# A change to a kernel

A Trainium2 kernel in Tile. Each change is traced through the code before it is run; then its result is given, and at the end why.

## The inputs

From the reference program:

~~~python
kernel_name = 'mk_gnn_preln_d1_gnn_r8_851e41'
_drawn_inputs = setup_inputs
def setup_inputs(seed: int=0):
    np.random.seed(seed)
    _w = jnp.asarray
    def _rec_inputs():
        import jax
        import jax.numpy as jnp
        _gk = jax.random.key(seed)
        x = -0.000202 + 1 * jax.random.normal(jax.random.fold_in(_gk, 1), (12500, 128), jnp.float32)
        src = jax.random.randint(jax.random.fold_in(_gk, 2), (200000,), 0, 12500, jnp.int32)
        dst = jnp.minimum((12500 * jax.random.uniform(jax.random.fold_in(_gk, 3), (200000,)) ** 2.0).astype(jnp.int32), 99999)
        _o = jnp.argsort(dst, stable=True)
        src = src[_o]
        dst = dst[_o]
        edge_attr_64 = 0.000155561 + 1.00019 * jax.random.normal(jax.random.fold_in(_gk, 11), (200000, 64), jnp.float32)
        return (x, src, dst, edge_attr_64)
    x, src, dst, edge_attr_64 = _rec_inputs()
    def _L0_gnn_setup():
        import jax, jax.numpy as jnp
        import numpy as np
        N_NODES, N_EDGES = (6250, 75000)
        NODE_DIM, EDGE_DIM = (128, 64)
        H, HD = (4, 32)
        key = jax.random.key(seed)
        k = jax.random.split(key, 6)
        node_features = jax.random.normal(k[0], (N_NODES, NODE_DIM), jnp.float32)
        edge_indices = jax.random.randint(k[1], (2, N_EDGES), 0, N_NODES, jnp.int32)
        edge_features = jax.random.normal(k[2], (N_EDGES, EDGE_DIM), jnp.float32)
        W_node = jax.random.normal(k[3], (H * HD, NODE_DIM), jnp.float32) / np.sqrt(NODE_DIM).astype(np.float32)
        W_edge = jax.random.normal(k[4], (H * HD, EDGE_DIM), jnp.float32) / np.sqrt(EDGE_DIM).astype(np.float32)
        a = jax.random.normal(k[5], (H, 3 * HD), jnp.float32)
        return {'node_features': node_features, 'edge_indices': edge_indices, 'edge_features': edge_features, 'W_node': W_node, 'W_edge': W_edge, 'a': a}
    _L0_gnn_all = _L0_gnn_setup()
    _L0_gnn_in = {k: v for k, v in _L0_gnn_all.items() if k in ('W_node', 'W_edge', 'a')}
    del _L0_gnn_all
    return {'x': x, 'src': src, 'dst': dst, 'edge_attr_64': edge_attr_64, 'L0_gnn_W_node': _L0_gnn_in['W_node'], 'L0_gnn_W_edge': _L0_gnn_in['W_edge'], 'L0_gnn_a': _L0_gnn_in['a']}
def setup_inputs(seed=0):
    import zlib
    import numpy as np
    out = dict(_drawn_inputs(seed))
    spreads = {}
    factors = {}
    for name, (base, spread) in spreads.items():
        noise = np.random.default_rng([zlib.crc32(name.encode()), seed]).standard_normal(out[name].shape)
        drawn = base * np.exp(spread * noise) if base else spread * noise
        out[name] = jnp.asarray(drawn.astype(out[name].dtype))
    for name, factor in factors.items():
        out[name] = (out[name] * factor).astype(out[name].dtype)
    return out
~~~

## The kernel

This version passes the check below. Parts that the changes do not touch are left out, as marked.

~~~python
from contextlib import ExitStack
import concourse.bass as bass
import concourse.tile as tile
from concourse import mybir
from concourse.masks import make_identity
from concourse._compat import with_exitstack
F32 = mybir.dt.float32
BF16 = mybir.dt.bfloat16
I32 = mybir.dt.int32
AF = mybir.ActivationFunctionType
OP = mybir.AluOpType
AX = mybir.AxisListType
P = 128
H, HD = 4, 32
HW = HD + 1
D = H * HD
EPS = 1e-5
SLOPE = 0.2
LN2 = 0.6931471805599453
R_CNT, R_SRC, ROW = H * HW, H * HW + 1, H * HW + 5
J = 4
GE = J * P
NE = GE - 1
WIN = 96
SPAN = 80
QG = 4
SBG = 16
PIECES = 3
SIDE = PIECES * H
NODE_T = 9
AT_ONCE = 4
RAW, MORE = 4, 2
QUADS = 8
ROWS_FROM, ROWS_AHEAD = 6, 9
BEHIND_COUNT, BEHIND_SUMS, LOADED = 5, 1, 12
SETS = max(NODE_T, QG * J)
PAD = 1 << 20
def blocks(total, step):
    return [(i, min(step, total - i)) for i in range(0, total, step)]
@with_exitstack
def kernel_body(
    ctx: ExitStack,
    tc: tile.TileContext,
    x: bass.AP,
    src: bass.AP,
    src_by_edge: bass.AP,
    dst: bass.AP,
    dst_by_edge: bass.AP,
    dst_rows: bass.AP,
    dst_ends: bass.AP,
    edge_t: bass.AP,
    w_node: bass.AP,
    w_node_t: bass.AP,
    w_edge2: bass.AP,
    a_cols: bass.AP,
    out: bass.AP,
    N: int,
    E: int,
):
    nc = tc.nc
    NP = x.shape[0]
    G = dst_rows.shape[0]
    NT = NP // P
    assert NT * P == NP >= N + WIN and x.shape[1] == D == P
    consts = ctx.enter_context(tc.tile_pool(name="consts", bufs=1))
    dram = ctx.enter_context(tc.tile_pool(name="dram", bufs=1, space=bass.MemoryType.DRAM))
    table = dram.tile([NP, ROW], F32, name="table")
    side = dram.tile([NP, SIDE], BF16, name="side")
    ident = consts.tile([P, P], F32, name="ident")
    make_identity(nc, ident)
    eps = consts.tile([P, 1], F32, name="eps")
    nc.vector.memset(eps, EPS)
    part = consts.tile([P, 1], F32, name="part")
    nc.gpsimd.iota(part, pattern=[[0, 1]], base=0, channel_multiplier=1,
                   allow_small_or_imprecise_dtypes=True)
    lane = consts.tile([P, SPAN], F32, name="lane")
    nc.gpsimd.iota(lane, pattern=[[1, SPAN]], base=0, channel_multiplier=0,
                   allow_small_or_imprecise_dtypes=True)
    ones = consts.tile([P, P], F32, name="ones")
    nc.vector.memset(ones, 1.0)
    srci = consts.tile([P, G, J], I32, name="srci")
    slot = consts.tile([P, G, J], F32, name="slot")
    node_at = consts.tile([P, G], F32, name="node_at")
    is_last = consts.tile([P, G, J], BF16, name="is_last")
    base_row = consts.tile([1, G], I32, name="base_row")
    base_side = consts.tile([1, G], I32, name="base_side")
    cont = consts.tile([1, G], F32, name="cont")
    thru = consts.tile([1, G], F32, name="thru")
    flag = consts.tile([1, 1], I32, name="flag")
    quads = blocks(G, QG)
    nq = len(quads)
    raw = RAW
# ... lines 93 to 95 left out
    ga_all = consts.tile([P, QUADS, QG, J, ROW], F32, name="ga")
    GA, GATHERED = {}, set()
    whole = lambda g: E - g * NE + 1 >= GE
    by_row = [ROWS_FROM + ROWS_AHEAD - -(k + 1) * P // ((BEHIND_COUNT + BEHIND_SUMS) * QG) for k in range(nq)]
    by_row = [q for q in by_row if q < nq and quads[q][1] == QG and whole(quads[q][0] + QG - 1)]
    is_by_row = lambda q, i, j: q in by_row and (i, j) == (QG - 1, J - 1)
    def gather(q, rows, width, lo, hi):
        g0, m = quads[q]
        ga = GA[q] = ga_all[:, q % QUADS]
        for i in range(lo, hi):
            n = -(-min(E - (g0 + i) * NE + 1, GE) // P)
            if n < J:
                nc.vector.memset(ga[:, i, n:, :], 0.0)
            for j in range(n):
                if is_by_row(q, i, j):
                    continue
                nc.gpsimd.indirect_dma_start(
                    out=ga[:, i, j, 0:width], out_offset=None, in_=rows,
                    in_offset=bass.IndirectOffsetOnAxis(ap=srci[:, g0 + i, j:j + 1], axis=0))
    def held_gather(q, i, rows, width):
        nc.vector.memset(ga_all[0:1, q % QUADS, i, 0, 0:1], 0.0)
        gather(q, rows, width, i, i + 1)
    def together(*steps):
        steps = list(steps)
        while steps:
            steps = [st for st in steps if next(st, steps) is not steps]
    by_tile = lambda d, t0, T: d.rearrange("(p t) c -> p t c", p=P)[:, t0:t0 + T, :]
    with tc.manual_schedule():
# ... lines 124 to 126 left out
        for _ in range(AT_ONCE):
            q, i = early.pop(0)
            gather(q, x, D, i, i + 1)
        n_early = len(early)
        def gather_early():
            q, i = early.pop(0)
            held_gather(q, i, x, D)
        wcat = consts.tile([P, ROW], F32, name="wcat")
        heads_of = lambda t: t[:, 0:H * HW].rearrange("p (h w) -> p h w", w=HW)
        wblk = consts.tile([P, 2 * H], F32, name="wblk")
        with tc.tile_pool(name="prep", bufs=1) as prep, tc.tile_pool(
            name="prep_ps", bufs=1, space=bass.MemoryType.PSUM
        ) as prep_ps:
            wn = prep.tile([P, D], F32, name="wn")
            nc.scalar.dma_start(wn, w_node)
            we = prep.tile([P, P], F32, name="we")
            nc.scalar.dma_start(we, w_edge2)
            ab = prep.tile([P, 3, H], F32, name="ab")
# ... lines 145 to 148 left out
            ws_ps = prep_ps.tile([P, 2, H], F32, name="ws_ps")
            nc.tensor.matmul(ws_ps, wn, ab[:, 0:2, :], start=True, stop=True)
            we_ps = prep_ps.tile([P, H], F32, name="we_ps")
# ... lines 152 to 158 left out
        def statistics(pool, rows, T):
            assert nc.vector.BN_STATS_DIM == 6
            stats = pool.tile([P, SETS, 6], F32, name="stats")
            for t in range(T):
                nc.vector.bn_stats(stats[:, t, :], rows[:, t, :])
                if t % 3 == 2 or t == T - 1:
                    yield
            two = stats[:, :T, :].rearrange("p t (o k) -> p t o k", k=3)
            both = pool.tile([P, SETS, 2], F32, name="both")
            nc.vector.tensor_tensor(both[:, :T, :], two[:, :, 0, 1:3], two[:, :, 1, 1:3], op=OP.add)
            apart = pool.tile([P, SETS], F32, name="apart")
            nc.vector.tensor_tensor(apart[:, :T], two[:, :, 0, 1], two[:, :, 1, 1], op=OP.subtract)
            nc.vector.scalar_tensor_tensor(apart[:, :T], apart[:, :T], D / 4, apart[:, :T],
                                           op0=OP.mult, op1=OP.mult)
            nc.vector.tensor_tensor(apart[:, :T], apart[:, :T], both[:, :T, 1], op=OP.add)
            rstd = pool.tile([P, SETS], F32, name="rstd")
            nc.scalar.activation(rstd[:, :T], apart[:, :T], AF.Sqrt, bias=eps, scale=1 / D)
            nc.vector.reciprocal(rstd[:, :T], rstd[:, :T])
            shift = pool.tile([P, SETS], F32, name="shift")
            nc.vector.scalar_tensor_tensor(shift[:, :T], both[:, :T, 0], -0.5, rstd[:, :T],
                                           op0=OP.mult, op1=OP.mult)
            return rstd, shift
        def scaled(to, rows, T, rstd, shift):
            for t in range(T):
                nc.scalar.activation(to[:, t, :], rows[:, t, :], AF.Relu,
                                     bias=shift[:, t:t + 1], scale=rstd[:, t:t + 1])
                if t % 3 == 2 or t == T - 1:
                    yield
        RAWS = {}
        def gathered_inputs(q):
            return GA[q][:, :raws(q)].rearrange("p g j r -> p (g j) r")[:, :, 0:D]
        def raw_statistics(pool, q):
            RAWS[q] = yield from statistics(pool, gathered_inputs(q), raws(q) * J)
        def raw_scaled(q):
            rows = gathered_inputs(q)
            yield from scaled(rows, rows, raws(q) * J, *RAWS.pop(q))
        def several(n, *steps):
            k = 0
            for st in steps:
                for _ in st:
                    k += 1
                    if k % n == 0:
                        yield
        def converted(q, psum, turn_pool, copy):
            ga = GA[q]
            m = raws(q)
            made = []
            def turned_over(i):
                hT_ps = psum.tile([P, 512], F32, name="acc")
                hT_ps = hT_ps.rearrange("p (j e) -> p j e", j=J)
                for j in range(J):
                    nc.tensor.transpose(hT_ps[:, j, :], ga[:, i, j, 0:D], ident)
                hT = turn_pool.tile([P, J, P], F32, name="hT_e", bufs=2)
                copy(hT, hT_ps)
                made.append(hT)
            turned_over(0)
            for i in range(m):
# ... lines 216 to 218 left out
                for k in range(J // 2):
                    row_ps = psum.tile([P, 512], F32, name="acc")
                    row_ps = row_ps.rearrange("p (j e) -> p j e", j=2)
                    for j in range(2):
                        nc.tensor.matmul(row_ps[:, j, :ROW], made[i][:, 2 * k + j, :],
                                         wcat, start=True, stop=True)
                    nc.scalar.copy(ga[:, i, 2 * k:2 * k + 2, :], row_ps[:, :, :ROW])
            rows = ga[:, :m].rearrange("p g j r -> p (g j) r")
            nc.scalar.copy(
                rows[:, :, 0:H * HW].rearrange("p t (h w) -> p t h w", w=HW)[:, :, :, HD],
                ones[:, 0:1].unsqueeze(2).to_broadcast([P, m * J, H]))
            nc.scalar.copy(rows[:, :, R_CNT], ones[:, 0:m * J])
            yield
        stay = ctx.enter_context(tc.tile_pool(name="stay", bufs=1))
        raw_pool = ctx.enter_context(tc.tile_pool(name="raw", bufs=2))
        load = ctx.enter_context(tc.tile_pool(name="load", bufs=3))
        EA, DB, PW = {}, {}, {}
        first = stay.tile([1, G], F32, name="first")
        last = stay.tile([1, G], F32, name="last")
        def fetch_features(q):
            g0, m = quads[q]
            ea = EA[q] = load.tile([P, QG, 2, P], F32, name="ea")
            nc.sync.dma_start(ea[:, :m], edge_t[:, g0:g0 + m])
        def fetch_targets(q):
            g0, m = quads[q]
            db = DB[q] = load.tile([SPAN, QG, GE], I32, name="db", bufs=2)
            nc.sync.dma_start(db[:, :m, :], dst.rearrange("(g e) -> g e", e=GE)[g0:g0 + m]
                              .unsqueeze(0).to_broadcast([SPAN, m, GE]))
        with tc.tile_pool(name="node", bufs=2) as node, tc.tile_pool(
            name="node_ps", bufs=2, space=bass.MemoryType.PSUM
        ) as node_ps, tc.tile_pool(name="index", bufs=1) as index, tc.tile_pool(
            name="index_ps", bufs=1, space=bass.MemoryType.PSUM
        ) as index_ps:
            di = index.tile([P, G, J], I32, name="di")
            ends_i = index.tile([1, 2, G], I32, name="ends_i")
# ... lines 254 to 256 left out
            def indexed():
                own = index.tile([1, G], F32, name="own")
# ... lines 259 to 272 left out
                for k, of in enumerate((first, last)):
                    w = index_ps.tile([P, G], F32, name=f"wide{k}")
                    nc.tensor.matmul(w, ones[0:1, :], of, start=True, stop=True)
                    wide_ps.append(w)
                yield
                nc.vector.tensor_scalar(node_at, wide_ps[0], part, None, op0=OP.add)
                yield
                nc.vector.tensor_tensor(slot, di, wide_ps[0].unsqueeze(2).to_broadcast([P, G, J]),
# ... lines 281 to 285 left out
                yield
                nc.vector.tensor_scalar(slot[0:1, :, 0], cont, -1.0, None, op0=OP.add)
                nc.vector.tensor_copy(is_last[0:1, :, 0], thru)
                yield
# ... lines 290 to 293 left out
            XT, HN, MV = {}, {}, {}
            tgt = node.tile([P, NT, H], F32, name="tgt", bufs=1)
            def load_nodes(b):
                if b < len(sets):
                    t0, T = sets[b]
                    XT[b] = node.tile([P, NODE_T, D], F32, name="xt", bufs=5)
                    nc.sync.dma_start(XT[b][:, :T, :], by_tile(x, t0, T))
            def node_statistics(b):
                if b < len(sets):
                    MV[b] = yield from statistics(node, XT[b], sets[b][1])
            def node_scaled(b):
                if b < len(sets):
                    HN[b] = node.tile([P, NODE_T, D], F32, name="hn", bufs=2)
                    yield from scaled(HN[b], XT.pop(b), sets[b][1], *MV.pop(b))
            waiting = []
            def turn_nodes(b, t1, m, row):
                hT_ps = node_ps.tile([P, 512], F32, name="hT_ps")
                hT_ps = hT_ps[:, 0:3 * P].rearrange("p (t e) -> p t e", e=P)
                for t in range(m):
                    nc.tensor.transpose(hT_ps[:, t, :], HN[b][:, t1 + t, :], ident)
                hT = node.tile([P, 3, P], F32, name="hT")
                nc.vector.tensor_copy(hT[:, :m, :], hT_ps[:, :m, :])
                waiting.append((b, t1, m, hT, row))
            def node_values():
                b, t1, m, hT, row = waiting.pop(0)
                row_ps = node_ps.tile([P, 512], F32, name="row_ps")
                row_ps = row_ps[:, 0:3 * 160].rearrange("p (t r) -> p t r", r=160)
                for t in range(m):
                    nc.tensor.matmul(row_ps[:, t, :ROW], hT[:, t, :], wcat, start=True, stop=True)
                nc.scalar.copy(row[:, t1:t1 + m, :], row_ps[:, :m, :ROW])
                t0, T = sets[b]
                if t1 + m < T:
                    return
                one = row[:, :T, 0:H * HW].rearrange("p t (h w) -> p t h w", w=HW)[:, :, :, HD]
                nc.vector.tensor_copy(tgt[:, t0:t0 + T, :], one)
                nc.vector.memset(one, 1.0)
                nc.vector.memset(row[:, :T, R_CNT:R_CNT + 1], 1.0)
                nc.sync.dma_start(by_tile(table, t0, T), row[:, :T, :])
            def pieces():
                tp = node.tile([P, NT, PIECES, H], BF16, name="tp", bufs=1)
                for k in range(PIECES):
                    nc.vector.tensor_copy(tp[:, :, k, :], tgt)
                    if k < PIECES - 1:
                        nc.vector.tensor_tensor(tgt, tgt, tp[:, :, k, :], op=OP.subtract)
                nc.sync.dma_start(side.rearrange("(p t) c -> p (t c)", p=P),
                                  tp.rearrange("p t k h -> p (t k h)"))
# ... lines 340 to 346 left out
            for b, (t0, T) in enumerate(sets):
# ... lines 348 to 351 left out
                row = node.tile([P, NODE_T, ROW], F32, name="row")
                later = node_statistics(b + 2)
                soon = node_scaled(b + 1)
                for t1, m in blocks(T, 3):
                    turn_nodes(b, t1, m, row)
                    if len(waiting) > 1:
                        node_values()
# ... lines 359 to 372 left out
            together(norm_raw)
    per = SBG // QG
    ends = [2, 2], [3, 3, 2, 2, 2, 2]
    amid = max(nq - sum(ends[0]) - sum(ends[1]), 0)
# ... lines 377 to 382 left out
    with tc.tile_pool(name="work", bufs=2) as work, \
            tc.tile_pool(name="turned", bufs=1) as turned, \
            tc.tile_pool(name="ps", bufs=1, space=bass.MemoryType.PSUM) as ps:
        XW, LG, AT, U, DR = {}, {}, {}, {}, {}
        const_ps = ps.tile([P, SPAN + G + QG * H], F32, name="const_ps")
# ... lines 388 to 391 left out
        tops = consts.tile([1, H, len(supers) + 1], F32, name="tops")
        nc.vector.memset(tops, 0.0)
        def groups(s):
            q0, m = supers[s]
            g0 = quads[q0][0]
            return g0, quads[q0 + m - 1][0] + quads[q0 + m - 1][1] - g0
        U8 = mybir.dt.uint8
        def windows(of, size, g, n, engine=mybir.EngineType.SP):
            return nc.values_load_multi_w_load_instructions(
                of[0:1, g:g + n], engines=[engine], min_val=0, max_val=(N - 1) * size,
                skip_runtime_bounds_check_because="a node's row")[1]
        as_bytes = lambda d: d.bitcast(U8)
        rows_at = lambda d, at, size, n=SPAN: as_bytes(d.rearrange("n c -> (n c)"))[
            bass.ds(at, n * size)].rearrange("(n c) -> n c", c=size)
        due = {"weights": [], "inputs": [], "results": []}
        def issue(*kinds, all_of=False):
            for kind in kinds:
                for _ in range(len(due[kind]) if all_of else min(1, len(due[kind]))):
                    nc.sync.dma_start(*due[kind].pop(0))
        def fetch_windows(q):
            g0, m = quads[q]
            pw = PW[q] = load.tile([SPAN, QG, SIDE], BF16, name="pw")
            at = windows(base_side, 2 * SIDE, g0, m)
            due["weights"] += [(as_bytes(pw[:, i, :]), rows_at(side, at[i], 2 * SIDE))
                               for i in range(m)]
        ROWS = {}
        def fetch_inputs(q):
            g0, m = quads[q]
            xw = XW[q] = work.tile([SPAN, QG, D], F32, name="xw", bufs=4)
            at = ROWS[q] = windows(base_row, 4 * D, g0, m)
            due["inputs"] += [(as_bytes(xw[:, i, :]), rows_at(x, at[i], 4 * D)) for i in range(m)]
        def fetch(q):
            if q not in EA:
                fetch_features(q)
            fetch_windows(q)
            if q not in GATHERED:
                GATHERED.add(q)
                gather(q, table, ROW, raws(q), quads[q][1])
        def fetch_rows(s):
            g0, m = groups(s)
            dr = DR[s] = turned.tile([SBG * H, NE + 2], I32, name="dr", bufs=2)
            nc.sync.dma_start(dr[0:H * m, :],
                              dst_rows[g0:g0 + m, :].unsqueeze(0).to_broadcast([H, m, NE + 2]))
        def open_logits(q):
            if q == supers[of_quad[q]][0]:
                fetch_rows(of_quad[q])
            if q + 2 < nq:
                fetch(q + 2)
            AT[q] = work.tile([SPAN, QG, GE], BF16, name="at")
            LG[q] = ps.tile([P, QG, J, PIECES, H], F32, name="lg")
        def logits(q, i):
            g0, m = quads[q]
            if i >= m:
                return
            ea, db, at, lg = EA[q], DB[q], AT[q], LG[q]
            sw = PW[q][:, i, :]
            nc.vector.tensor_tensor(
                at[:, i, :], node_ps[0:SPAN, g0 + i:g0 + i + 1].to_broadcast([SPAN, GE]),
                db[:, i, :],
                op=OP.is_equal)
            for w in range(2):
                for j in (2 * w, 2 * w + 1):
                    nc.tensor.matmul(lg[:, i, j].rearrange("p k h -> p (k h)"),
                                     at[:, i, j * P:(j + 1) * P], sw,
                                     start=i + j == 0, stop=False, skip_group_check=True)
                nc.tensor.matmul(lg[:, i, 2 * w:2 * w + 2, 0, :], ea[:, i, w, :], wblk,
                                 start=False, stop=True, skip_group_check=True)
        ST = {}
        def add_pieces(q):
            if q not in ST:
                m = quads[q][1]
                st = ST[q] = work.tile([P, QG, J, H], F32, name="st")
                nc.vector.tensor_reduce(st[:, :m], LG[q][:, :m].rearrange("p g j k h -> p g j h k"),
                                        AX.X, OP.add)
        def add_sources(q):
            s = of_quad[q]
            g0, m = quads[q]
            s0, sm = groups(s)
            if s not in U:
                U[s] = turned.tile([P, J, SBG * H], F32, name="U", bufs=2)
            u = U[s][:, :, 0:sm * H].rearrange("p j (h g) -> p g j h", h=H)[:, g0 - s0:g0 - s0 + m]
            add_pieces(q)
            nc.vector.tensor_tensor(u, ST.pop(q)[:, :m], GA[q][:, :m, :, R_SRC:R_SRC + H], op=OP.add)
            for kept in (EA, DB, PW, AT, LG):
                del kept[q]
        class acc_pool:
            @staticmethod
            def tile(shape, dtype, name):
                return ps.tile(shape, dtype, name=name, bufs=3)
        XS = {}
        def run_on(n):
            unread = ps.tile([P, QG, J, PIECES, H], F32, name="lg")
            unread = unread.rearrange("p i j k h -> p (i j k h)")[:, 0:P]
            for _ in range(n):
                nc.tensor.matmul(unread, ident, ones, start=True, stop=True)
        def softmax(s):
            g0, m = groups(s)
            R = m * H
            dr = DR.pop(s)
            kp = turned.tile([SBG * H, GE + 1], F32, name="kp")
            nc.vector.tensor_tensor(kp[:R, 1:GE], dr[:R, 1:NE + 1], dr[:R, 0:NE], op=OP.is_equal)
# ... lines 493 to 497 left out
            flush()
            u = U.pop(s)
            t_ps = ps.tile([SBG * H, GE], F32, name="t_ps")
            for j in range(J):
                nc.tensor.transpose(t_ps[:R, j * P:(j + 1) * P], u[:, j, :R], ident)
            low = turned.tile([P, NE], F32, name="low")
# ... lines 504 to 507 left out
            run = turned.tile([SBG * H, GE], F32, name="run")
            nc.vector.memset(run[:R, 0:1], 0.0)
            run_e = run[:R, 1:GE]
            nc.vector.tensor_tensor_scan(run_e, same, att, initial=0.0, op0=OP.mult, op1=OP.max)
            nc.scalar.copy(low[:R], att)
            ex_ps = ps.tile([P, 2 * J * SBG * H], F32, name="ex_ps", bufs=2)
            other = ex_ps[:, J * SBG * H:]
# ... lines 515 to 517 left out
            ends = turned.tile([1, H, SBG + 1], F32, name="ends")
            nc.vector.tensor_copy(ends[:, :, 0], tops[:, :, s])
            for h in range(H):
                nc.vector.tensor_tensor_scan(ends[:, h, 1:m + 1], thru[:, g0:g0 + m],
                                             row_ps[:, h * m:(h + 1) * m], initial=tops[:, h, s:s + 1],
                                             op0=OP.mult, op1=OP.max)
            nc.vector.tensor_copy(tops[:, :, s + 1], ends[:, :, m])
            into = turned.tile([1, SBG * H], F32, name="into")
            nc.vector.tensor_tensor(into[:, :R].rearrange("o (h g) -> o h g", h=H), ends[:, :, 0:m],
                                    cont[:, g0:g0 + m].unsqueeze(1).to_broadcast([1, H, m]), op=OP.mult)
            col_ps = other[0:R, 0:1]
            nc.tensor.matmul(col_ps, into[:, :R], ones[0:1, 0:1], start=True, stop=True)
            if s == len(supers) - 1:
                run_on(12)
            yield
            col = turned.tile([SBG * H, 1], F32, name="col")
            nc.vector.tensor_copy(col[:R], col_ps)
            nc.vector.tensor_tensor_scan(att, same, att, initial=col[:R], op0=OP.mult, op1=OP.max)
            top = att
            nc.vector.tensor_tensor_scan(top[:, ::-1], same_next[:, ::-1], att[:, ::-1],
                                         initial=0.0, op0=OP.mult, op1=OP.max)
            ex = turned.tile([SBG * H, GE], F32, name="ex")
            nc.vector.memset(ex[:R, 0:1], 0.0)
            nc.vector.tensor_tensor(ex[:R, 1:GE], low[:R], top, op=OP.subtract)
            nc.scalar.activation(ex[:R, 1:GE], ex[:R, 1:GE], AF.Exp)
            if state.pop("held", None):
                divide(*divisions.pop(0))
            fac = turned.tile([SBG * H, 1], F32, name="fac")
            nc.scalar.activation(fac[:R], top[:, 0:1], AF.Exp, bias=col[:R], scale=-1.0)
            nc.vector.scalar_tensor_tensor(run_e, same_next, 0.0, top,
                                           op0=OP.is_equal, op1=OP.mult)
            diag = turned.tile([SBG * H, SBG * H], F32, name="diag")
            nc.vector.tensor_scalar(diag[:R, :R], ident[:R, :R], fac[:R], None, op0=OP.mult)
            yield
            for j in range(J):
                nc.tensor.transpose(ex_ps[:, j * SBG * H:j * SBG * H + R], ex[:R, j * P:(j + 1) * P],
                                    ident[:R, :R])
            other = acc_pool.tile([P, 512], F32, name="acc")
            fac_ps = other[:, 0:R]
            nc.tensor.matmul(fac_ps, ones[:R, :], diag[:R, :R], start=True, stop=True)
            facs = turned.tile([P, SBG * H], F32, name="facs", bufs=2)
            nc.scalar.copy(facs[:, :R], fac_ps)
            top_ps = other[:, 512 - J * SBG * H:].rearrange("p (j r) -> p j r", j=J)[:, :, 0:R]
            for j in range(J):
                nc.tensor.transpose(top_ps[:, j, :], run[:R, j * P:(j + 1) * P], ident[:R, :R])
            if s == len(supers) - 1:
                run_on(2)
            xs = turned.tile([P, J, SBG * (H + 1)], F32, name="xs", bufs=2)
            nc.vector.memset(xs[:, :, 0:m], 1.0)
            nc.scalar.copy(xs[:, :, m:m + R], top_ps)
            XS[s] = ex_ps[:, 0:J * SBG * H].rearrange("p (j r) -> p j r", j=J), xs, facs
            yield
        ROW_TILES = {}
        def loaded_by_row():
            def sources_of(q):
                g = quads[q][0] + QG - 1
                of = work.tile([1, P], I32, name="of")
                nc.sync.dma_start(of, src.rearrange("(o e) -> o e", o=1)[:, (g + 1) * GE - P:(g + 1) * GE])
                return of
            of = sources_of(by_row[0]) if by_row else None
            yield
            for k, q in enumerate(by_row):
                at_row = work.tile([1, P], I32, name="at_row")
                nc.vector.tensor_scalar(at_row, of, float(4 * ROW), None, op0=OP.mult)
                tile_q = work.tile([P, ROW], F32, name="by_row")
                for p in range(P):
                    if p == P // 2 and k + 1 < len(by_row):
                        of = sources_of(by_row[k + 1])
                    if p % LOADED == 0:
                        at = windows(at_row, 4 * ROW, p, min(LOADED, P - p), mybir.EngineType.Activation)
                    nc.scalar.dma_start(as_bytes(tile_q[p:p + 1, :]),
                                        rows_at(table, at[p % LOADED], 4 * ROW, 1))
                    if p == P - 1:
                        ROW_TILES[q] = tile_q
                    yield
        def load_rows(q, n):
            for _ in range(n if q >= ROWS_FROM else 0):
                next(row_steps, None)
        row_steps = loaded_by_row()
        next(row_steps)
        begun, divisions = [], []
        state = {}
        def complete():
            division = divisions.pop(0) if divisions and "held" not in state else None
            if begun:
                complete_group(*begun.pop())
            if division:
                divide(*division)
        def complete_group(q, i, ga, hot, pt, acc, fc):
            g0, m = quads[q]
            g = g0 + i
            if g:
                before = state["before"]
                nc.vector.tensor_tensor(
                    ga[0:1, i, 0, 0:H * HW].rearrange("p (h w) -> p h w", w=HW),
                    before[WIN:WIN + 1, 0:H * HW].rearrange("p (h w) -> p h w", w=HW),
                    fc.unsqueeze(2).to_broadcast([1, H, HW]), op=OP.mult)
                nc.scalar.copy(ga[0:1, i, 0, R_CNT:R_CNT + 1], before[WIN:WIN + 1, R_CNT:R_CNT + 1])
                load_rows(q, BEHIND_COUNT)
            nc.tensor.matmul(acc, hot[:, i, 0, :], ga[:, i, 0, :], start=False, stop=True)
            nc.scalar.copy(pt[:, i, :], acc)
            state["before"] = acc
            load_rows(q, BEHIND_SUMS)
            parts = {nq - 1: (2, 3), nq - 2: (2,), nq - 3: (2,), nq - 4: (2,)}.get(q, ())
            if i + 1 in parts or i == m - 1:
                lo = max([k for k in parts if k <= i], default=0)
                den = work.tile([SPAN, QG, H], F32, name="den")
                nc.scalar.activation(den[:, lo:i + 1, :], pt[0:SPAN, lo:i + 1, R_SRC:R_SRC + H],
                                     AF.Exp, scale=-1.0)
                divisions.append((q, pt, den, lo, i + 1))
        FREE = 2
        HOT, RES = {}, {}
        hot_all = work.tile([P, 3, QG, J, WIN + 1], F32, name="hot", bufs=1)
        nc.vector.memset(hot_all[:, :, :, :, SPAN:WIN], 0.0)
        def marks(q):
            g0, m = quads[q]
            hot = hot_all[:, q % 3]
            nc.scalar.copy(hot[:, :m, :, WIN], is_last[:, g0:g0 + m, :])
            if q >= nq - FREE:
                for i in range(m):
                    for j in range(J):
                        nc.gpsimd.tensor_scalar(hot[:, i, j, 0:SPAN], lane, slot[:, g0 + i, j:j + 1],
                                                None, op0=OP.is_equal)
            return hot
        def sums(q):
# ... lines 643 to 648 left out
            s0, sm = groups(s)
            ga = GA.pop(q)
            heads = lambda t: t[:, :, 0:sm * H].rearrange("p j (h g) -> p j h g", h=H)
            ex, xs, facs = XS[s]
            fc = facs[WIN:WIN + 1, 0:sm * H].rearrange("p (h g) -> p h g", h=H)
            pt = work.tile([WIN + 1, QG, ROW], F32, name="pt", bufs=3)
            hot = HOT.pop(q) if q in HOT else marks(q)
            beside = xs[:, :, 0:sm * (H + 1)].rearrange("p j (h g) -> p g j h", g=sm)
            nc.scalar.copy(ga[:, :m, :, R_CNT:R_SRC + H], beside[:, g0 - s0:g0 - s0 + m])
            def weigh(i):
                if i < m:
                    val = ga[:, i, :, 0:H * HW].rearrange("p j (h w) -> p j h w", w=HW)
                    weight = heads(ex)[:, :, :, g0 + i - s0]
                    nc.vector.tensor_tensor(
                        val, val, weight.unsqueeze(3).to_broadcast([P, J, H, HW]), op=OP.mult)
            ahead = 1 if q >= nq - 2 else 0
            for i in range(ahead):
                weigh(i)
            for i in range(m):
                g = g0 + i
                if q == nq - 1 - FREE and i == 1:
                    for k in range(FREE):
                        HOT[nq - FREE + k] = marks(nq - FREE + k)
                weigh(i + ahead)
                if q < nq - FREE:
                    nc.vector.tensor_tensor(
                        hot[:, i, :, 0:SPAN], lane_ps.unsqueeze(1).to_broadcast([P, J, SPAN]),
                        slot[:, g, :].unsqueeze(2).to_broadcast([P, J, SPAN]), op=OP.is_equal)
                if q == nq - 3 and i == 1:
                    yield
                acc = ps.tile([P, 512], F32, name="acc", bufs=3)[0:WIN + 1, 0:ROW]
                for j in range(1, J):
                    nc.tensor.matmul(acc, hot[:, i, j, :], ga[:, i, j, :], start=j == 1, stop=False)
                complete()
                begun.append((q, i, ga, hot, pt, acc, fc[:, :, g - s0]))
                issue("inputs", "results", *(["inputs"] * 3 if q == nq - 3 else []))
                yield
        def divide(q, pt, den, lo, hi):
            issue("results", *(["inputs"] if q >= nq - 3 else []), all_of=True)
            n, R = hi - lo, SPAN
            xw = XW[q][:, lo:hi]
            pt = pt[0:R, lo:hi]
            den = den[:, lo:hi]
            val = pt[:, :, 0:H * HW].rearrange("p g (h w) -> p g h w", w=HW)
            nc.vector.scalar_tensor_tensor(
                den, pt[:, :, R_CNT:R_CNT + 1].to_broadcast([R, n, H]), float(E), den,
                op0=OP.subtract, op1=OP.mult)
            nc.vector.scalar_tensor_tensor(den, den, -1.0, val[:, :, :, HD],
                                           op0=OP.mult, op1=OP.add)
            nc.vector.reciprocal(share_ps[0:R, :n, :], den)
            if not lo:
                RES[q] = work.tile([SPAN, QG, D], F32, name="res")
            res = RES[q][:, lo:hi]
            nc.vector.tensor_tensor(
                res[:, :n, :].rearrange("p g (h d) -> p g h d", d=HD), val[:, :, :, 0:HD],
                share_ps[0:R, :n, :].unsqueeze(3).to_broadcast([R, n, H, HD]), op=OP.mult)
            add = nc.gpsimd if q == nq - 2 or q == nq - 3 and lo else nc.vector
            add.tensor_tensor(res[:, :n, :], res[:, :n, :], xw, op=OP.add)
            due["results"] += [(rows_at(out, ROWS[q][lo + i], 4 * D), as_bytes(res[:, i, :]))
                               for i in range(n)]
            if q >= nq - 4:
                issue("results", all_of=True)
        def all_logits(q):
            flush()
            open_logits(q)
            if q in by_row:
                nc.scalar.copy(GA[q][:, QG - 1, J - 1, :], ROW_TILES.pop(q))
            for i in range(QG):
                logits(q, i)
                issue("weights")
                if i == QG - 1 and q + 2 < nq:
                    issue("weights", all_of=True)
                    fetch_targets(q + 2)
                yield
            state["logits"] = q
        def flush():
            if "logits" in state:
                add_sources(state.pop("logits"))
        def late(q, copy=nc.scalar.copy):
            return [converted(q, acc_pool, work, copy)]
        def normed(q):
            return several(2, raw_statistics(raw_pool, q), raw_scaled(q))
        def checked():
            bad = turned.tile([1, 2, G], F32, name="bad")
            nc.vector.tensor_tensor(bad[:, 0, :], last, first, op=OP.subtract)
            yield
            nc.vector.tensor_scalar(bad[:, 0, :], bad[:, 0, :], float(SPAN - 1), None, op0=OP.is_gt)
            yield
            nc.vector.tensor_tensor(bad[:, 1, 1:G], first[:, 1:G], first[:, 0:G - 1],
                                    op=OP.subtract)
            yield
            nc.vector.tensor_scalar(bad[:, 1, 1:G], bad[:, 1, 1:G], float(SPAN), None, op0=OP.is_gt)
            nc.vector.tensor_scalar(bad[:, 1, 0:1], first[:, G - 1:G], float(N - SPAN), None,
                                    op0=OP.is_lt)
            yield
            fell = turned.tile([P, -(-G // P)], F32, name="fell")
            nc.vector.memset(fell, 0.0)
            for k, (g0, n) in enumerate(blocks(G, P)):
                rows = turned.tile([P, NE + 1], I32, name="rows")
                nc.scalar.dma_start(rows[:n], dst_rows[g0:g0 + n, 0:NE + 1])
                yield
                falls = turned.tile([P, NE], F32, name="low")
                nc.vector.tensor_tensor(falls[:n], rows[:n, 1:NE + 1], rows[:n, 0:NE], op=OP.is_lt)
                nc.vector.tensor_reduce(fell[:n, k:k + 1], falls[:n], AX.X, OP.max)
                yield
            fell_ps = acc_pool.tile([P, 512], F32, name="acc")[0:1, 0:fell.shape[1]]
            nc.tensor.matmul(fell_ps, ones[:, 0:1], fell, start=True, stop=True)
            worst = turned.tile([1, 3], F32, name="worst")
            nc.vector.tensor_reduce(worst[:, 1:2], fell_ps, AX.X, OP.max)
            yield
            nc.vector.tensor_reduce(worst[:, 0:1], bad.rearrange("o b g -> o (b g)"), AX.X, OP.max)
            yield
            nc.vector.tensor_tensor(worst[:, 2:3], worst[:, 0:1], worst[:, 1:2], op=OP.add)
            nc.vector.tensor_scalar(worst[:, 2:3], worst[:, 2:3], 0.5, None, op0=OP.is_gt)
            nc.vector.tensor_copy(flag, worst[:, 2:3])
            yield
        with tc.manual_schedule():
# ... lines 766 to 772 left out
            def some(*numbers):
                for n in numbers:
                    for _ in range(min(n, len(held))):
                        held_gather(*held.pop(0), table, ROW)
                    yield
            together(some(2, 0, 1, 0, 1), *late(0, on_vector), normed(1))
# ... lines 779 to 817 left out
    with tc.If(redo > 0):
        tile_any_order(tc, x, src, dst, edge_t, table, side, wblk, ident, part, out, by_tile, E)
@with_exitstack
def tile_any_order(ctx, tc, x, src, dst, edge_t, table, side, wblk, ident, part, out, by_tile, E):
    nc = tc.nc
    NP, EP = x.shape[0], src.shape[0]
    NT = NP // P
    pool = ctx.enter_context(tc.tile_pool(name="any", bufs=1))
    psum = ctx.enter_context(tc.tile_pool(name="any_ps", bufs=1, space=bass.MemoryType.PSUM))
    dram = ctx.enter_context(tc.tile_pool(name="any_dram", bufs=1, space=bass.MemoryType.DRAM))
    states = dram.tile([NP + P, ROW], F32, name="states")
    zero = pool.tile([P, 9, ROW], F32, name="zero")
# ... lines 830 to 833 left out
    trash = pool.tile([P, 1], F32, name="trash")
    nc.vector.tensor_scalar(trash, part, float(NP), None, op0=OP.add)
    mid = pool.tile([P, 1], F32, name="mid")
    nc.vector.memset(mid, 63.0 * LN2)
    power = pool.tile([P, 1], F32, name="power")
    nc.scalar.activation(power, part, AF.Exp, bias=mid, scale=-LN2)
    bound = pool.tile([P, 1], F32, name="bound")
# ... lines 841 to 844 left out
    with tc.For_i(0, EP // (2 * P), 1) as pair:
        eT = pool.tile([P, 1, P], F32, name="any_eT")
        nc.sync.dma_start(eT, pairs[:, bass.ds(pair, 1), :])
        lg = psum.tile([P, 2, H], F32, name="any_lg")
        nc.tensor.matmul(lg, eT[:, 0, :], wblk, start=True, stop=True)
        for c in range(2):
            si = pool.tile([P, 1], I32, name="any_si")
            di = pool.tile([P, 1], I32, name="any_di")
            nc.sync.dma_start(si, src_c[bass.ds(pair * 2 + c, 1)].rearrange("c p o -> (c p) o"))
            nc.sync.dma_start(di, dst_c[bass.ds(pair * 2 + c, 1)].rearrange("c p o -> (c p) o"))
            dfl = pool.tile([P, 1], F32, name="any_df")
            nc.vector.tensor_scalar(dfl, di, float(NP - 1), None, op0=OP.min)
            nc.vector.tensor_copy(di, dfl)
            ga = pool.tile([P, ROW], F32, name="any_ga")
            tg = pool.tile([P, SIDE], BF16, name="any_tg")
            st = pool.tile([P, ROW], F32, name="any_st")
            for o, i, ix in ((ga, table, si), (tg, side, di),
                             (st, states[0:NP], di)):
                nc.gpsimd.indirect_dma_start(
                    out=o, out_offset=None, in_=i,
                    in_offset=bass.IndirectOffsetOnAxis(ap=ix[:, 0:1], axis=0))
            dT = psum.tile([P, P], F32, name="any_dT")
            nc.tensor.transpose(dT, dfl.to_broadcast([P, P]), ident)
            same = pool.tile([P, P], F32, name="any_same")
            nc.vector.tensor_tensor(same, dT, dfl.to_broadcast([P, P]), op=OP.is_equal)
            att = pool.tile([P, H], F32, name="any_att")
            nc.vector.tensor_tensor(att, lg[:, c, :], ga[:, R_SRC:R_SRC + H], op=OP.add)
            for k in range(PIECES):
                nc.vector.tensor_tensor(att, att, tg[:, k * H:(k + 1) * H],
                                        op=OP.add)
            nc.vector.scalar_tensor_tensor(att, att, SLOPE, att, op0=OP.mult, op1=OP.max)
            aT = psum.tile([P, H, P], F32, name="any_aT")
            for h in range(H):
                nc.tensor.transpose(aT[:, h, :], att[:, h:h + 1].to_broadcast([P, P]), ident)
            masked = pool.tile([P, H, P], F32, name="any_masked")
            nc.vector.tensor_tensor(masked, aT, same.unsqueeze(1).to_broadcast([P, H, P]), op=OP.mult)
            top = pool.tile([P, H], F32, name="any_top")
# ... lines 882 to 884 left out
            ex = pool.tile([P, 2, H], F32, name="any_ex")
# ... lines 886 to 892 left out
            sums = psum.tile([P, ROW], F32, name="any_sums")
            nc.tensor.matmul(sums[:, 0:R_SRC + 1], same, ga[:, 0:R_SRC + 1], start=True, stop=True)
            acc = st[:, 0:H * HW].rearrange("p (h w) -> p h w", w=HW)
            nc.vector.tensor_tensor(acc, acc, ex[:, 1, :].unsqueeze(2).to_broadcast([P, H, HW]),
                                    op=OP.mult)
            nc.vector.tensor_tensor(st[:, 0:R_SRC], st[:, 0:R_SRC], sums[:, 0:R_SRC], op=OP.add)
            nc.vector.tensor_copy(old, top)
            late = pool.tile([P, 2], F32, name="any_late")
# ... lines 901 to 903 left out
            ati = pool.tile([P, 1], I32, name="any_ati")
            nc.vector.tensor_tensor(ati, late[:, 1:2], trash, op=OP.add)
            nc.gpsimd.indirect_dma_start(
                out=states, out_offset=bass.IndirectOffsetOnAxis(ap=ati[:, 0:1], axis=0),
                in_=st, in_offset=None)
    for t0, T in blocks(NT, 9):
        tab = pool.tile([P, 9, ROW], F32, name="any_tab")
        nc.sync.dma_start(tab[:, :T, :], by_tile(states[0:NP], t0, T))
        xt = pool.tile([P, 9, D], F32, name="any_xt")
        nc.sync.dma_start(xt[:, :T, :], by_tile(x, t0, T))
        others = pool.tile([P, 9], F32, name="any_others")
        nc.vector.tensor_scalar(others[:, :T], tab[:, :T, R_CNT], -1.0, float(E),
                                op0=OP.mult, op1=OP.add)
        den = pool.tile([P, 9, H], F32, name="any_den")
        nc.scalar.activation(den[:, :T, :], tab[:, :T, R_SRC:R_SRC + H], AF.Exp, scale=-1.0)
        nc.vector.tensor_tensor(den[:, :T, :], den[:, :T, :],
                                others[:, :T].unsqueeze(2).to_broadcast([P, T, H]), op=OP.mult)
        val = tab[:, :T, 0:H * HW].rearrange("p t (h w) -> p t h w", w=HW)
        nc.vector.tensor_tensor(den[:, :T, :], den[:, :T, :], val[:, :, :, HD], op=OP.add)
        nc.vector.reciprocal(den[:, :T, :], den[:, :T, :])
        res = pool.tile([P, 9, D], F32, name="any_res")
        nc.vector.tensor_tensor(
            res[:, :T, :].rearrange("p t (h d) -> p t h d", d=HD), val[:, :, :, 0:HD],
            den[:, :T, :].unsqueeze(3).to_broadcast([P, T, H, HD]), op=OP.mult)
        nc.vector.tensor_tensor(res[:, :T, :], res[:, :T, :], xt[:, :T, :], op=OP.add)
        nc.sync.dma_start(by_tile(out, t0, T), res[:, :T, :])
_INS = ['x', 'src', 'dst', 'edge_attr_64', 'L0_gnn_W_node', 'L0_gnn_W_edge', 'L0_gnn_a']
def laid_out(x, src, dst, edge, w_node, w_edge, a):
    import numpy as np
    N, E = x.shape[0], src.shape[0]
    G = -(-E // NE)
    NP = -(-(N + WIN) // P) * P
    fill = G * NE - E
    def grouped(v, pad):
        v = np.concatenate([v, np.full((fill, *v.shape[1:]), pad, v.dtype)])
        v = v.reshape(G, NE, *v.shape[1:])
        return np.concatenate([np.full((G, 1, *v.shape[2:]), pad, v.dtype), v], 1)
# ... lines 941 to 943 left out
    before = np.concatenate([minus, places[:-1, -1]])
    after = np.concatenate([places[1:, 1], minus])
# ... lines 946 to 966 left out
def kernel(**inputs):
# ... lines 968 to 974 left out
    for name, v in laid_out(*[_np.asarray(inputs[n]) for n in _INS]).items():
        v = _np.ascontiguousarray(v)
        arrays[f"in_{name}_dram"] = v
        args.append(nc.dram_tensor(f"in_{name}_dram", v.shape, _mybir.dt.from_np(v.dtype), kind="ExternalInput").ap())
    N, E = inputs["x"].shape[0], inputs["src"].shape[0]
    args.append(nc.dram_tensor("out_0_dram", arrays["in_x_dram"].shape, _mybir.dt.float32, kind="ExternalOutput").ap())
# ... lines 981 to 985 left out
~~~

## The check

Each version is built for the chip and then run in the instruction-level simulator with its race detector on. The run must end, and the outputs must be finite and agree with the reference within bounds. A version can fail by a data race, a semaphore race, a deadlock, NaN or inf, wrong values, a read of memory that it has not written, or a refusal by the build. The simulator fills memory that was never written with NaN and refuses most reads of bytes that still belong to an earlier tile. Tile gives a tile its slot at its first write; tiles of one tag take their slots in the order in which the code first writes them, while other ready work may be reordered; a deadlock over slots is found when the kernel is built.

## Change 1, to the kernel above

~~~diff
--- before.py
+++ after.py
@@ -568,6 +568,7 @@
             XS[s] = ex_ps[:, 0:J * SBG * H].rearrange("p (j r) -> p j r", j=J), xs, facs
             yield
         ROW_TILES = {}
+        rows_in = tc.alloc_semaphore("rows_in")
         def loaded_by_row():
             def sources_of(q):
                 g = quads[q][0] + QG - 1
@@ -585,10 +586,13 @@
                         of = sources_of(by_row[k + 1])
                     if p % LOADED == 0:
                         at = windows(at_row, 4 * ROW, p, min(LOADED, P - p), mybir.EngineType.Activation)
-                    nc.scalar.dma_start(as_bytes(tile_q[p:p + 1, :]),
-                                        rows_at(table, at[p % LOADED], 4 * ROW, 1))
+                    row = nc.scalar.dma_start(as_bytes(tile_q[p:p + 1, :]),
+                                              rows_at(table, at[p % LOADED], 4 * ROW, 1))
+                    row.then_inc(rows_in, 16)
+                    tc.no_tile_sem_insts.add(row.ins.name)
+                    tc.add_to_no_dep_group(f"rows{q}", row.ins)
                     if p == P - 1:
-                        ROW_TILES[q] = tile_q
+                        ROW_TILES[q] = tile_q, 16 * P * (k + 1)
                     yield
         def load_rows(q, n):
             for _ in range(n if q >= ROWS_FROM else 0):
@@ -712,7 +716,11 @@
             flush()
             open_logits(q)
             if q in by_row:
-                nc.scalar.copy(GA[q][:, QG - 1, J - 1, :], ROW_TILES.pop(q))
+                tile_q, count = ROW_TILES.pop(q)
+                nc.scalar.wait_ge(rows_in, count)
+                taken = nc.scalar.copy(GA[q][:, QG - 1, J - 1, :], tile_q)
+                tc.declare_no_dep(taken.ins, group=f"rows{q}", reason="rows_in counts these rows")
+                tc.declare_fence(taken.ins, group=f"rows{q}")
             for i in range(QG):
                 logits(q, i)
                 issue("weights")
~~~

### Trace

1. The hunks, in order.
 - Hunk 1 allocates one semaphore, `rows_in`, before `loaded_by_row`.
 - Hunk 2 gives each row DMA (scalar queue, `table` to `tile_q[p:p+1, :]`, tag "by_row", 2 buffers) `then_inc(rows_in, 16)`. It takes the DMA out of Tile's own semaphores, puts it in group `rows{q}`, and stores the pair `tile_q, 16 * P * (k + 1)`.
 - Hunk 3 adds `nc.scalar.wait_ge(rows_in, count)` before the ScalarE copy into `GA[q][:, QG - 1, J - 1, :]`. It removes that copy's tracked dependence on the group and declares a fence.

2. Which quads are affected? E = 200000 and NE = 511 give G = 392 and nq = 98. `-(k + 1) * P // 24` is the negated ceiling, so by_row is 15 + ceil(128(k+1)/24).
 - k=0 gives 21, k=1 gives 26, k=2 gives 31, and k=14 gives 95.
 - k=15 would give 101, past nq.
 - Group 383 of quad 95 is whole, so there are 15 tiles.
 - The counts are 2048, 4096, ..., 30720.

3. Do the increments add up to the counts? Each tile issues p = 0..127, one DMA each, at 16 apiece, which is 2048. Tile 0 brings 2048, tile 7 ends at 16384 and tile 14 at 30720. The threshold is the exact total of tiles 0..k, so it is reachable. The increment of 16 is the legal DMA step.

4. Can the wait block its own producers? The waits and the DMAs are both on the scalar queue. `ROW_TILES.pop(q)` finds an entry only after the p = 127 DMA has been written in the code, so all producers of tiles 0..k stand before the wait. `ROW_TILES[q] = tile_q, 16 * P * (k + 1)` is stored after the last `then_inc`. This rules out a hang from this cause.

5. New names and shapes. `tile_q` in `all_logits` is unpacked from the pair just before use. `count` is a Python int. The local `row` inside `loaded_by_row` shadows nothing read there. The copy is still [128, 137] fp32, SBUF to SBUF, on ScalarE. No memory is added.

6. Slot reuse: tiles k and k+2 share a slot of "by_row". Could tile 2's rows overwrite tile 0 while it is being copied? Tile 2's DMAs are in group `rows31` and the copy of tile 0 in `rows21`. The exemption is `group=f"rows{q}"`, so the WAR edge from that copy to the later DMAs is not in one group and stays tracked. The copy keeps its Tile semaphore, since only `row.ins.name` is added to `no_tile_sem_insts`. Tile 0's own DMAs stand behind the wait and the fence.

7. The source: `table` is written by the node phase before this block. The DMAs' dependence on those writes is outside the group, because only row DMAs are added to it. Partitions p of one tile are disjoint, so the WAW exemption among them costs nothing.

8. Which increments may meet `wait_ge(rows_in, 2048)`? This depends on how many rows of tile 1 are issued before that wait. The rate is `load_rows(q, BEHIND_COUNT)` plus `load_rows(q, BEHIND_SUMS)`, 6 a group and 24 a quad, from quad 6. Quads 6 to 10 bring 120, and quad 11 brings rows 121 to 128, then starts tile 1.

9. Where does `all_logits(21)` stand? The driving loop is left out, but a bound comes from `ga_all[:, q % QUADS]`. `open_logits(21)` calls `fetch(23)`, whose gather writes slot 23 % 8 = 7 for groups past the raw ones, and quad 15 uses the same slot. The data of quad 15 is read by `sums(15)`, so for right values those sums are written earlier. By then the completed groups from quads 6 to 15 number at least 39, since one group lags in `begun`. That is at least 234 rows, about 106 of them belonging to tile 1.
 - This bound leans on how raw quads are gathered, which is partly left out.
 - ROWS_AHEAD = 9 is consistent with it: logits of 21 go beside sums of about 12 at the earliest, past quad 11 where tile 1 begins.
 - A middle trip, k=7: the wait is for 16384 at quad 15 + 43 = 58. After sums of 52, about 47 × 24 = 1128 rows are issued against 1024 needed.
 - The last trip, k=14, has no later tile and only its own increments remain.

10. Does anything order tile 1's increments after tile 0's landings? Tile 1 is in the other buffer, so it has no slot wait on tile 0. `at_row` and `of` for tile 1 depend on the `src` load and a VectorE multiply, neither of which waits on tile 0's rows. The windows' register loads read `at_row` only. The only relation left is issue order on the scalar queue.

11. Is that order enough? The Trainium skill on DMA (Bandwidth & Descriptors) states that completion is not FIFO per issuing engine, and that two DMAs in flight sharing one semaphore can let a wait for 16·(k+1) pass before DMA k has fully landed. On HWDGE a transfer that uses few engines also has the remaining 16 − k increments written at once by the sequencer. A one-partition row can be such a transfer, so even its issue can put most of its 16 in the count. With 128 + 106 rows issued, up to 3744 increments could be present, and 2048 can be met with a row of tile 0 outstanding.

12. Does another wait cover the gap? Before the change Tile tracked each row DMA for the copy. Now `tc.no_tile_sem_insts.add(row.ins.name)` and `declare_no_dep` remove that, leaving only the count. The copy would then read a partition whose DMA may still be writing. In simulated time tile 0's last row was issued some quads earlier, so values would most likely still be right. What remains is that the wait is not tied to a definite set of increments.

13. Ranking. The counts, slots and queue order hold, so hang, build refusal and wrong values are unlikely. The fault met first is the shared `rows_in`: the wait for quad 21 can be met by quad 26's increments, and the same pattern recurs for most later tiles. The data race on `tile_q` is its consequence. The forecast is a semaphore race. The doubt is whether the checker takes one queue's completions as ordered, in which case this version would pass.

Verdict before the run: it fails with a semaphore race (chance of passing: 38 in 100).

### Result

The version failed with a semaphore race.

~~~text
SemaphoreRace: Activation (I-6030) waits for semaphore $100 rows_in >= 2048, which can be met by Activation (I-3455) (incremented it to 16), Activation (I-3456) (incremented it to 32), Activation (I-3457) (incremented it to 48), Activation (I-3458) (incremented it to 64), Activation (I-3459) (incremented it to 80), Activation (I-3462) (incremented it to 96), Activation (I-3487) (incremented it to 112), Activation (I-3488) (incremented it to 128), Activation (I-3489) (incremented it to 144), Activation (I-3490) (incremented it to 160), Activation (I-3491) (incremented it to 176), Activation (I-3494) (incremented it to 192), Activation (I-3538) (incremented it to 208), Activation (I-3539) (incremented it to 224), Activation (I-3540) (incremented it to 240), Activation (I-3541) (incremented it to 256), Activation (I-3542) (incremented it to 272), Activation (I-3545) (incremented it to 288),
~~~

## Trying a fix

Step 13 names this fault: I-6030 is quad 21's wait for 2048 of `rows_in`. The printed list of increments, from I-3455 on, is cut off. Each tile in flight needs its own semaphore, so the two buffers of "by_row" call for two, used by alternate tiles.

~~~diff
--- before.py
+++ after.py
@@ -569,5 +569,5 @@
             yield
         ROW_TILES = {}
-        rows_in = tc.alloc_semaphore("rows_in")
+        rows_in = [tc.alloc_semaphore(f"rows_in{b}") for b in range(2)]
         def loaded_by_row():
             def sources_of(q):
@@ -589,9 +589,9 @@
                     row = nc.scalar.dma_start(as_bytes(tile_q[p:p + 1, :]),
                                               rows_at(table, at[p % LOADED], 4 * ROW, 1))
-                    row.then_inc(rows_in, 16)
+                    row.then_inc(rows_in[k % 2], 16)
                     tc.no_tile_sem_insts.add(row.ins.name)
                     tc.add_to_no_dep_group(f"rows{q}", row.ins)
                     if p == P - 1:
-                        ROW_TILES[q] = tile_q, 16 * P * (k + 1)
+                        ROW_TILES[q] = tile_q, rows_in[k % 2], 16 * P * (k // 2 + 1)
                     yield
         def load_rows(q, n):
@@ -717,6 +717,6 @@
             open_logits(q)
             if q in by_row:
-                tile_q, count = ROW_TILES.pop(q)
-                nc.scalar.wait_ge(rows_in, count)
+                tile_q, landed, count = ROW_TILES.pop(q)
+                nc.scalar.wait_ge(landed, count)
                 taken = nc.scalar.copy(GA[q][:, QG - 1, J - 1, :], tile_q)
                 tc.declare_no_dep(taken.ins, group=f"rows{q}", reason="rows_in counts these rows")
~~~

Tile k+1 now counts elsewhere. Tile k+2 shares tile k's semaphore, but its DMAs reuse the slot and stand after tile k's wait and copy on the scalar queue, so that wait cannot miscount them. Thresholds are exact totals: eight even tiles reach 16384 and seven odd ones 14336. One more semaphore is a small cost. The main risk is a data race that the first fault hid, should the fence not cover the slot's reuse. Chance of passing: 84 in 100.

The patched version passed the check.

The run confirms that two semaphores used by alternate tiles close the race, and that the second fault which the forecast feared does not appear in the check; the patched version was not run on a chip. The patch cures the fault: tile k+2 already had to wait for the slot, so no overlap is given up, only one more semaphore is taken. That its DMAs stand after tile k's copy in the queue rests partly on the left-out driving loop.

## Why change 1 failed

The deciding rule is the Trainium skill's DMA page (Bandwidth & Descriptors): completion is not FIFO per issuing engine, and DMAs in flight need a semaphore per slot. Before the change, Tile's own tracking of each row DMA protected the copy. After it only the shared count did, so a chip could copy stale rows, though the long lead makes it improbable (not run).

The trace in hindsight. The forecast was right. Step 11 decided it, resting on step 8's count and step 10's finding that only queue order ties the two tiles. Step 9 leaned on the left-out driving loop and partly left-out gathers, and said so. The result settles step 13's doubt: for this wait on the shared `rows_in`, the checker does not take one queue's increments as ordered. The patched version passes with that order still not relied on within a count. Neither run shows whether any value would have been wrong, which step 12 thought unlikely.

To carry over. When a hand-made semaphore replaces tracked DMA dependences for a multi-buffered tile, check whether the next buffer's DMAs add to the same count and are ordered neither after the wait nor after the increments that it counts; a threshold equal to the right total proves nothing then.
